# A change to a kernel

A Trainium2 kernel in raw Bass. Each change is traced through the code before it is run; then its result is given, and at the end why.

## The inputs

From the reference program:

~~~python
kernel_name = 'mk_seq_preln_d1_jaxref_r8_5134b7'
~~~

The reference program's inputs, by name, type and shape:

~~~text
L0_attn_x: float32 [4, 1024, 128]
L0_attn_time_decay: float32 [128]
L0_attn_time_mix_k: float32 [1, 1, 128]
L0_attn_time_mix_v: float32 [1, 1, 128]
L0_attn_time_mix_r: float32 [1, 1, 128]
L0_attn_Wk: float32 [128, 128]
L0_attn_Wv: float32 [128, 128]
L0_attn_Wr: float32 [128, 128]
L0_attn_Wo: float32 [128, 128]
L0_attn_ln_g: float32 [128]
L0_attn_ln_b: float32 [128]
L0_ffn_ew: float32 [6, 3]
L0_ffn_act_w: float32 [6]
L0_ffn_We: float32 [20, 128, 128]
L0_ffn_be: float32 [20, 128]
L0_ffn_Wq: float32 [6, 128, 128]
L0_ffn_Wk: float32 [6, 128, 128]
L0_ffn_Wv: float32 [6, 128, 128]
L0_ffn_Wo: float32 [6, 128, 128]
L0_ffn_ln_g: float32 [128]
L0_ffn_ln_b: float32 [128]
~~~

## The kernel

This version passes the check below. Parts that the changes do not touch are left out, as marked.

~~~python
from contextlib import ExitStack
# ... lines 2 to 8 stand in the diff
P = 128
BANK = 512
NODES = 6
MAX_PREV = 5
H = 8
VW = 32
# ... lines 15 to 22 stand in the diff
def ascending_runs(slots):
    runs = []
    for i, part in enumerate(slots):
        if runs and part == runs[-1][1] + runs[-1][2]:
            runs[-1][2] += 1
# ... lines 28 to 30 left out
def node_sources(c):
    first = sum(min(i + 1, MAX_PREV) for i in range(c))
    n = min(c + 1, MAX_PREV)
    return (first + n - 1, first, first + n // 2), (c - n, c - n + n // 2)
def build(nc, x, time_decay, mix_k, mix_v, mix_r, Wk, Wv, Wr, Wo, ln_g, ln_b, ew, act_w, We, be,
          fWq, fWk, fWv, fWo, fln_g, fln_b, out):
    B, S, D = x.shape
    DH = D // H
    NCH = S // P
    NHALF = S // BANK
    CPB = BANK // P
    NR = HG * CPB
    UNITS = NODES * B
    GPU = (H // HG) * NHALF
    UC = GPU * NCH
# ... lines 46 to 52 stand in the diff
    LAST_STEP = STEPS + 2 * NCH
    ctx = ExitStack()
    with ctx:
        def sb(name, shape, dt=F32):
            return ctx.enter_context(nc.sbuf_tensor(name, shape, dt))
        def dram(name, shape, dt=F32):
            return nc.dram_tensor(name, shape, dt, kind="Internal").ap()
        def sem(name):
            return ctx.enter_context(nc.semaphore(name))
        def sems(names):
# ... lines 63 to 81 stand in the diff
        den_pack = sb("den_pack", [P, H * S // P])
        rden_pack = sb("rden_pack", [P, H * S // P])
        w_edge_q = sb("w_edge_q", [P, NODES, D])
        w_q = sb("w_q", [P, NODES, D])
        w_o = sb("w_o", [P, NODES, D])
        w_k_fold = sb("w_k_fold", [P, NODES, D])
        w_v_fold = sb("w_v_fold", [P, NODES, D])
        v_bias = sb("v_bias", [P, NODES, D])
        col = sb("col", [P, 64])
        ident = sb("ident", [P, P])
        carried_col = sb("carried_col", [P, B, 2])
        out_g = sb("out_g", [P, D])
# ... lines 94 to 102 stand in the diff
        rstd = sb("rstd", [P, 2 * B + 1, CPB])
        neg_half = sb("neg_half", [P, CPB])
        mixing = sb("mixing", [P, 6, BANK])
        mixing_xT = sb("mixing_xT", [P, BANK + 1])
        w_time_t = sb("w_time_t", [P, 7, D])
        bank = [ctx.enter_context(nc.psum_tensor(f"bank{i}", [P, BANK], F32)) for i in range(8)]
        ST_BANKS, MAX_BANKS, CTX_BANK, MISC = (0, 1, 2), (3, 4, 5), 6, 7
        p_wt, p_we, p_be, p_fold, p_mt, p_mk, p_mv, p_mr, p_mo, p_mt2 = sems(
            "p_wt p_we p_be p_fold p_mt p_mk p_mv p_mr p_mo p_mt2")
        p_st, p_mx, p_ctx, p_q, p_kh, p_qh, p_v, p_o, p_ft, p_last = sems(
# ... lines 113 to 139 stand in the diff
        raw_wq = we_t[:, 18:18 + NODES, :]
        DMA = 16
        TIME_LOADS = 4 + 1 + 3 + 2
# ... lines 143 to 156 stand in the diff
                      raw[:, :, :].rearrange("p u s -> p (u s)")[:, 0:BANK + 1], own_xT, own_xT, own_xT, own_xT]
        EARLY = 4
        x_nat = [node_ring[:, b, 1, :] for b in range(B)]
        last_y, last_x2, last_den = (mixing_f[:, k * S:(k + 1) * S] for k in range(3))
        td = col[:, C_TD:C_TD + 1].to_broadcast([P, BANK])
        def half_of(hf):
            return slice(hf * BANK, (hf + 1) * BANK)
# ... lines 164 to 167 left out
        MIX_STAGES = 18
        EARLY_AT = ((0, 0), (1, 2), (2, 6), (3, 8))
        WEIGHTS_AT, UNIT0_AT = 8, 2 + MIX_STAGES
        FOLDS_AT = UNIT0_AT + 3 - NODES
        TURNS = 8 + MIX_STAGES + 1
        LATE_AT = ((4, -13), (5, 6), (6, 25), (7, 44))
        def late_stages(s):
            return [(i, s - at) for i, at in LATE_AT if 0 <= s - at < MIX_STAGES]
        def early_stages(t):
# ... lines 177 to 182 stand in the diff
            turns = [0]
            def any_bank():
                turns[0] += 1
                return turns[0] % 4
            def free_bank(i):
# ... lines 188 to 190 left out
            def turn_four(i, srcs, signal):
# ... lines 192 to 194 left out
                done.then_inc(signal, 1)
            def mix(i, k, pick):
# ... lines 197 to 203 left out
                if k in (PROJ_K, PROJ_V, PROJ_R):
# ... lines 205 to 209 left out
                    e.matmul(bk[:, :], w_time_t[:, 2 * n + 1, :], xT[:, 0:BANK], start=False, stop=True).then_inc(
                        (p_mk, p_mv, p_mr)[n], 1)
                    freed[at] = ((a_ek, v_ekv, a_er)[n], i + 1)
                if k == OUT:
# ... lines 214 to 217 left out
                    else:
                        e.wait_ge(g_gate, i + 1 - EARLY)
# ... lines 220 to 310 left out
            def stages(s, half):
                u, r = divmod(s, UC)
                nxt, prev = u + 1, u - 1
# ... lines 314 to 337 left out
            e.wait_ge(d_time, DMA * TIME_LOADS)
# ... lines 339 to 346 left out
            for t in range(TURNS):
# ... lines 348 to 350 left out
                if 0 <= w < 3:
                    if w == 0:
                        e.wait_ge(d_weights, DMA * WEIGHT_LOADS)
# ... lines 354 to 366 left out
                if z == 0:
                    e.wait_ge(a_fold, 1)
# ... lines 369 to 377 left out
            e.wait_ge(a_fold, NODES)
            ring = 0
            for s in range(-LOOKAHEAD, LAST_STEP):
                for j in range(HG):
                    n = HG * s + j
                    if 0 <= s < STEPS:
                        G, chunk = divmod(s, NCH)
                        u, g = divmod(G, GPU)
                        hg, qh = divmod(g, NHALF)
                        h = hg * HG + j
                        i = ST_BANKS[n % 3]
                        if n >= 3:
                            e.wait_ge(a_exp, n - 2)
# ... lines 391 to 409 stand in the diff
                            e.wait_ge(v_mx, ring - 2)
                        elif i in freed:
# ... lines 412 to 419 stand in the diff
                        G = (s + LOOKAHEAD - 1) // NCH
                        if j == 3 and s % NCH == 2 and 0 <= G < GROUPS:
                            i = MAX_BANKS[ring % 3]
                            e.wait_ge(v_mx, ring - 2)
                            e.wait_ge(v_cmb, G + 1)
                            e.transpose(bank[i][0:NR, 0:P], max_col[:, G % 2, :], ident[:, :]).then_inc(p_mx, 1)
                            ring += 1
                z = s - 1
                if 0 <= z < STEPS:
                    G, chunk = divmod(z, NCH)
                    u, g = divmod(G, GPU)
                    hg = g // NHALF
                    e.wait_ge(a_exp, HG * z + HG)
                    if chunk == 0:
# ... lines 434 to 437 left out
                        if G > 0:
                            e.wait_ge(a_cv, G)
# ... lines 440 to 443 left out
        def scalar_program(e):
            def mix(i, k):
# ... lines 446 to 452 left out
                if k == PROJ_K:
                    e.wait_ge(p_mk, i + 1)
                    e.activation(ek, bank[where["k", i]][:, :], ACT.Exp).then_inc(a_ek, 1)
                if k == PROJ_R:
                    e.wait_ge(p_mr, i + 1)
                    e.activation(er, bank[where["r", i]][:, :], ACT.Exp, scale=-1.0).then_inc(a_er, 1)
                if k == DEN and i < EARLY:
                    e.wait_ge(a_er, i + 1)
                    e.activation(er, er, ACT.Copy, bias=1.0).then_inc(a_r1, 1)
                if k == TURN2:
                    e.wait_ge(p_mt2, i + 1)
                    e.activation(node_ring[:, i // 2, 0, half_of(i % 2)], bank[where["turn2", i]][:, :],
                                 ACT.Copy).then_inc(a_node, 1)
            def replicate_bias(c):
# ... lines 467 to 469 left out
                e.activation(we_t[:, 12 + c, :], be_cols[:, ev:ev + 1].to_broadcast([P, P]), ACT.Copy).then_inc(a_rep, 1)
            def fold(c):
# ... lines 472 to 474 left out
                if c == 0:
                    e.wait_ge(d_weights, DMA * WEIGHT_LOADS)
# ... lines 477 to 483 left out
                e.activation(col[:, C_BK + c:C_BK + c + 1], bk[:, 3 * P:3 * P + 1], ACT.Copy, scale=ewk).then_inc(a_fold, 1)
            def evict_q(u, hf):
                c, b = divmod(u, B)
                e.wait_ge(p_q, 2 * u + hf + 1)
                if c == 0:
                    e.wait_ge(d_x2_out[b], DMA * NHALF)
                    e.wait_ge(a_fold, 1)
                elif c < NODES - 1:
                    e.wait_ge(d_spill[b], DMA * c)
                e.activation(node_ring[:, b, (c + 1) % 2, half_of(hf)], bank[where["q", u, hf]][:, :], ACT.Identity,
                             bias=col[:, C_BQ + c:C_BQ + c + 1]).then_inc(a_q, 1)
            def evict_head_k(u, hf):
                c, _ = divmod(u, B)
                e.wait_ge(p_kh, 2 * u + hf + 1)
                if u > 0:
# ... lines 499 to 517 stand in the diff
                if b > 0:
                    e.wait_ge(d_out, DMA * b)
                e.activation(last_y[:, half_of(hf)], bank[MISC][:, :], ACT.Copy).then_inc(a_ft, 1)
            def last_turn(hf):
                e.wait_ge(p_last, 2 * hf + 2)
                if hf == 0:
                    e.wait_ge(d_out, DMA * (B - 1))
                e.activation(last_y[:, half_of(hf)], bank[MISC][:, :], ACT.Copy).then_inc(a_last, 1)
            def stages(s, half):
                u, r = divmod(s, UC)
                nxt, prev = u + 1, u - 1
                if 1 <= nxt < UNITS:
                    k = r - shift_of(nxt)
                    if half == 0:
                        if k in (0, 1):
                            evict_q(nxt, k)
                        if k in (2, 3):
# ... lines 535 to 544 stand in the diff
                    last_turn(0)
                if (s, half) == (STEPS + 6, 0):
                    last_turn(1)
                if half == 1:
                    for i, k in late_stages(s):
                        mix(i, k)
            e.wait_ge(d_time, DMA * TIME_LOADS)
# ... lines 552 to 559 left out
            e.activation(w_time_t[:, 6, :], bk[:, 3 * P:4 * P], ACT.Copy).then_inc(a_wt, 1)
            for t in range(TURNS):
# ... lines 562 to 564 left out
                if 0 <= w < 3:
                    e.wait_ge(p_we, w + 1)
                    e.activation(we_t[:, 4 * w:4 * w + 4, :].rearrange("p n d -> p (n d)"), bank[where["edge", w]][:, :],
                                 ACT.Copy).then_inc(a_we, 1)
                if w == 3:
                    e.wait_ge(p_be, 1)
                    e.activation(be_cols, bank[where["be"]][:, 0:NE], ACT.Copy).then_inc(a_be, 1)
# ... lines 572 to 578 left out
                z = t - UNIT0_AT
                if z == 0:
                    for hf in range(NHALF):
                        evict_head_k(0, hf)
                    for hf in range(NHALF):
                        evict_q(0, hf)
# ... lines 585 to 595 stand in the diff
                    if 0 <= s < STEPS:
                        i = ST_BANKS[n % 3]
                        if n == 0:
                            e.wait_ge(p_mt2, EARLY)
                        if n >= E_SLOTS and (n - E_SLOTS) % HG in (0, 2):
                            e.wait_ge(p_ctx, (n - E_SLOTS) // HG + 1)
                        e.wait_ge(p_st, n + 1)
                        e.activation(e_ring[:, n % E_SLOTS, :], bank[i][:, :], ACT.Exp, scale=EXP_SCALE).then_inc(a_exp, 1)
                    if j % 2:
                        stages(s, j // 2)
                if s > 0 and s % NCH == 0 and s // NCH <= GROUPS:
                    G = s // NCH - 1
                    if G >= 2:
                        e.wait_ge(d_ctx[G % 2], ctx_moves(G - 2))
                    if G - 2 >= LAST * GPU:
                        e.wait_ge(d_last_den, DMA * HG * (G - LAST * GPU))
                    e.wait_ge(p_ctx, NCH * (G + 1))
                    e.activation(raw[:, G % 2, :], bank[CTX_BANK][:, :], ACT.Copy).then_inc(a_cv, 1)
# ... lines 614 to 619 left out
        def vector_program(e):
            own = [0]
            def step(done):
                own[0] += 1
                done.then_inc(v_own, 1)
            def after():
                e.wait_ge(v_own, own[0])
# ... lines 627 to 631 left out
            def inverse(area, of_variance, signal):
# ... lines 633 to 637 left out
                e.tensor_scalar(vareps[:, area, :], meanvar[:, area, :, 1], *of_variance, ALU.mult, ALU.add).then_inc(signal, 1)
# ... lines 639 to 644 left out
            def mix(i, k):
# ... lines 646 to 654 left out
                if k == APPLY:
                    e.wait_ge(g_rs1, i + 1)
                    if i >= EARLY:
                        e.wait_ge(p_mt2, i)
                    apply(y, xs, i).then_inc(v_y, 1)
                if k == TURN:
# ... lines 661 to 664 left out
                    else:
# ... lines 666 to 668 left out
                        e.tensor_copy(xT[:, 0:1], mixing_xTs[i - 1][:, BANK:BANK + 1]).then_inc(v_pad, 1)
                if k == PROJ_V:
                    e.wait_ge(p_mv, i + 1)
                    e.wait_ge(a_ek, i + 1)
                    e.tensor_tensor(ekv, bank[where["v", i]][:, :], ek, ALU.mult).then_inc(v_ekv, 1)
                if k == DEN:
# ... lines 675 to 677 left out
                    e.tensor_tensor_scan(y, td, ek, 0.0 if hf == 0 else keep[0], ALU.mult, ALU.add).then_inc(v_den, 1)
# ... lines 679 to 688 left out
                if k == PRODUCT:
                    if i < EARLY:
                        e.wait_ge(a_r1, i + 1)
                    else:
                        e.wait_ge(g_r1, i - EARLY + 1)
                    e.wait_ge(v_den, i + 1)
                    e.scalar_tensor_tensor(out=er, in0=y, scalar=WKV_EPS, in1=er, op0=ALU.add, op1=ALU.mult).then_inc(v_prod, 1)
# ... lines 696 to 700 left out
                if k == GATE and i < EARLY:
                    e.wait_ge(v_inv, 2 * i + 2)
                    after()
                    e.tensor_tensor(ekv, num, ek, ALU.mult).then_inc(v_gate, 1)
                if k == OUT:
                    e.wait_ge(p_mo, i + 1)
                    e.tensor_tensor(xs, bank[where["out", i]][:, :], xs, ALU.add).then_inc(v_x2, 1)
# ... lines 708 to 712 left out
                if k == APPLY2:
                    e.wait_ge(g_rs2, i + 1)
                    if i >= EARLY:
                        e.wait_ge(g_gate, i - EARLY + 1)
                    apply(num, xs, i).then_inc(v_n2, 1)
            def order_heads():
                e.wait_ge(d_weights, DMA * WEIGHT_LOADS)
                for dst, raw_ in ((w_k_fold, raw_w[:, W_KV:W_KV + NODES, :]), (w_q, raw_wq)):
                    e.tensor_copy(dst[:, :, :].rearrange("p n (d h) -> p n d h", h=H),
                                  raw_.rearrange("p n (h d) -> p n d h", h=H)).then_inc(v_order, 1)
# ... lines 723 to 738 stand in the diff
                bias = v_bias[:, c, :].rearrange("p (o h d) -> p o h d", o=1, h=H).to_broadcast([P, CPB, H, DH])
                if u >= 2:
                    e.wait_ge(p_ctx, UC * (u - 1))
                if u == 1 and hf == 0:
                    e.wait_ge(p_mt2, EARLY)
                if u == 0:
                    e.wait_ge(a_fold, NODES)
# ... lines 746 to 749 left out
            def add_out(u, hf):
# ... lines 751 to 753 left out
                e.tensor_tensor(node, bank[MISC][:, :], node, ALU.add).then_inc(v_oa, 1)
            def final_norm(u, k):
# ... lines 756 to 759 left out
                if k % 3 == 0:
                    e.wait_ge(a_ft, n)
# ... lines 762 to 767 left out
            def last_invert(hf, k):
                den = last_den[:, hf * BANK + k * P:hf * BANK + (k + 1) * P]
                if k == 0:
                    e.wait_ge(d_last_den, DMA * HG * (3 + hf))
                step(e.reciprocal(den, den))
            def last_normalise(hf):
                after()
                e.wait_ge(d_ctx[hf], ctx_moves(LAST * GPU + 2 + hf))
                e.tensor_tensor(ctxT[:, half_of(hf)], ctxT[:, half_of(hf)], last_den[:, half_of(hf)], ALU.mult).then_inc(v_ctx, 1)
            def last_add(hf):
                node = node_ring[:, B - 1, NODES % 2, half_of(hf)]
                e.wait_ge(p_last, 2 * hf + 1)
                e.tensor_tensor(node, bank[MISC][:, :], node, ALU.add).then_inc(v_lo, 1)
            def last_norm(hf, k):
                y = last_y[:, half_of(hf)]
                if k == 0:
                    e.wait_ge(a_last, hf + 1)
# ... lines 785 to 790 left out
            def last_affine(hf):
# ... lines 792 to 799 left out
                e.wait_ge(d_x2_last[hf], DMA)
                e.tensor_tensor(y, y, x2, ALU.add).then_inc(v_z, 1)
            def stages(s, half):
                u, r = divmod(s, UC)
                nxt, prev = u + 1, u - 1
# ... lines 805 to 847 left out
            e.wait_ge(d_time, DMA * TIME_LOADS)
            e.tensor_scalar(col[:, C_OMM:C_OMM + 3], col[:, C_MIX:C_MIX + 3], -1.0, 1.0, ALU.mult, ALU.add).then_inc(v_omm, 1)
# ... lines 850 to 862 left out
                        evict_v(0, hf)
            ring = 0
            for s in range(-LOOKAHEAD, LAST_STEP):
                for j in range(HG):
# ... lines 867 to 873 stand in the diff
                        e.tensor_reduce(max_half[:, G % 2, row, kh:kh + 1], bank[MAX_BANKS[ring % 3]][:, :],
                                        AX_X, ALU.max).then_inc(v_mx, 1)
                        ring += 1
                    if j % 2:
                        stages(s, j // 2)
# ... lines 879 to 888 stand in the diff
                    e.wait_ge(v_mx, ring)
                    e.tensor_reduce(max_col[:, G % 2, :], max_half[:, G % 2, :, :], AX_X, ALU.max).then_inc(v_cmb, 1)
        def negated(G):
            return min(NCH * HG * (G + 1) + HG, NCH * HG * GROUPS) + G + 1
        def gpsimd_program(e):
            latest, counts = [], {}
            def signal(done, to):
                counts[to] = counts.get(to, 0) + 1
                done.then_inc(to, 1)
                latest[:] = [to, counts[to]]
            def step(done):
                signal(done, g_own)
            def after():
                if latest:
                    e.wait_ge(*latest)
# ... lines 904 to 906 left out
            def mix(i, k):
# ... lines 908 to 914 left out
                if k == DEN and i >= EARLY:
                    e.wait_ge(a_er, i + 1)
                    after()
                    signal(e.tensor_scalar(er, er, 1.0, None, ALU.add), g_r1)
                if k == GATE and i >= EARLY:
# ... lines 920 to 950 stand in the diff
                signal(e.tensor_tensor(ctxT[:, :], ctxT[:, :], rden_bc[:, :], ALU.mult), g_norm)
            def affine(u):
                b = u % B
                y3 = last_y.rearrange("p (k c) -> p k c", c=D)
                g3, b3 = (t[:, :].rearrange("p (o c) -> p o c", o=1).to_broadcast([P, NCH, D]) for t in (out_g, out_b))
                e.wait_ge(v_fn, 2 * b + 2)
                after()
                step(e.tensor_tensor(y3, y3, g3, ALU.mult))
                after()
                step(e.tensor_tensor(y3, y3, b3, ALU.add))
                after()
                e.wait_ge(d_x2in, DMA * (b + 1))
                after()
                signal(e.tensor_tensor(last_y, last_y, last_x2, ALU.add), g_out)
# ... lines 965 to 979 stand in the diff
                    if prev // B == NODES - 1:
                        if (r, half) in ((17, 1), (19, 0)):
                            e.wait_ge(v_fvar, 2 * (prev % B) + (r - 17) // 2 + 1)
                            power(2 * B, g_rsf)
# ... lines 984 to 988 left out
                        power(2 * B, g_rsl)
                if half == 1:
                    for i, k in late_stages(s):
                        mix(i, k)
# ... lines 993 to 998 stand in the diff
                            pattern=[[-1, P]], channel_multiplier=1), g_ident)
            after()
            signal(e.memset(v_aug[:, 0, :, :, DH:VW], 1.0), g_vones)
# ... lines 1002 to 1020 stand in the diff
            for s in range(-LOOKAHEAD, LAST_STEP):
                for half in range(2):
                    stages(s, half)
        def sync_program(e):
            def load_x(b):
                e.dma_start(x_nat[b].rearrange("p (k c) -> p k c", c=D),
                            x[b].rearrange("(k p) c -> p k c", p=P)).then_inc(d_x[b], DMA)
            def column(dst, src_):
                e.dma_start(dst, src_.rearrange("(p a) -> p a", a=1)).then_inc(d_time, DMA)
            def spread(dst, src_, n):
                e.dma_start(dst, src_.rearrange("(a n) -> a n", a=1).to_broadcast([P, n])).then_inc(d_weights, DMA)
            def mix(i, k):
                b, hf = divmod(i, 2)
                if k == STAT2:
                    e.wait_ge(v_x2, i + 1)
                    e.dma_start(x2_dram[b, :, hf * CPB:(hf + 1) * CPB, :],
                                xs_of(i).rearrange("p (k c) -> p k c", c=D)).then_inc(d_x2_out[b], DMA)
                if k == TURN2 and hf == 1:
# ... lines 1039 to 1066 stand in the diff
                    return
                node = node_sources(c)[1][which] + 1
                e.wait_ge(d_spill[b], DMA * (node + 1))
                if which == 0:
                    e.wait_ge(p_v, 2 * u)
                else:
                    e.wait_ge(p_kh, 2 * u + 2)
                e.dma_start(src[:, :], node_dram[node, b]).then_inc(d_src, DMA)
            def move_max(G):
# ... lines 1076 to 1088 stand in the diff
                r = G % 2
                e.wait_ge(a_cv, G + 1)
                if g == 0 and u > 0:
                    e.wait_ge(p_o, 2 * u)
                if u == LAST:
                    for j in range(HG):
                        h = hg * HG + j
                        e.dma_start(last_den[h * DH:(h + 1) * DH, half_of(qh)],
                                    raw[j * VW + DH:(j + 1) * VW, r, :]).then_inc(d_last_den, DMA)
                for j in range(HG):
                    h = hg * HG + j
                    e.dma_start(ctxT[h * DH:(h + 1) * DH, half_of(qh)], raw[j * VW:j * VW + DH, r, :]).then_inc(d_ctx[r], DMA)
                if u < LAST:
                    e.dma_start(den_dram[u % 2, hg * HG:(hg + 1) * HG, half_of(qh)], raw[DH:P:VW, r, :]).then_inc(d_ctx[r], DMA)
            def load_den(u):
                for r in range(2):
                    e.wait_ge(d_ctx[r], ctx_moves(u * GPU + 2 + r))
                e.dma_start(den_pack[:, :], den_dram[u % 2].rearrange("h (a s) -> (h a) s", s=H * S // P)).then_inc(d_den_in, DMA)
            def spread_rden(u):
                e.wait_ge(v_rec, u + 1)
                e.dma_start(rden_dram[u % 2].rearrange("h (a s) -> (h a) s", s=H * S // P), rden_pack[:, :]).then_inc(d_rden_out, DMA)
                e.wait_ge(d_rden_out, DMA * (u + 1))
                if u > 0:
                    e.wait_ge(g_norm, u)
                else:
                    e.wait_ge(p_mr, EARLY)
                for h in range(H):
                    e.dma_start(rden_bc[h * DH:(h + 1) * DH, :],
                                rden_dram[u % 2, h:h + 1, :].to_broadcast([DH, S])).then_inc(d_rden_in, DMA)
# ... lines 1118 to 1121 left out
            def load_final_x2(u):
                b = u % B
                if b > 0:
                    e.wait_ge(g_out, b)
                e.dma_start(last_x2.rearrange("p (k c) -> p k c", c=D), x2_dram[b]).then_inc(d_x2in, DMA)
            def store_final(u):
                b = u % B
                e.wait_ge(g_out, b + 1)
                e.dma_start(out[b].rearrange("(k p) c -> p k c", p=P),
                            last_y.rearrange("p (k c) -> p k c", c=D)).then_inc(d_out, DMA)
            def load_last_x2(hf):
                if hf == 0:
                    e.wait_ge(g_out, B - 1)
                e.dma_start(last_x2[:, half_of(hf)].rearrange("p (k c) -> p k c", c=D),
                            x2_dram[B - 1][:, hf * CPB:(hf + 1) * CPB, :]).then_inc(d_x2_last[hf], DMA)
            def store_last(hf):
                e.wait_ge(v_z, hf + 1)
                e.dma_start(out[B - 1, hf * BANK:(hf + 1) * BANK, :].rearrange("(k p) c -> p k c", p=P),
                            last_y[:, half_of(hf)].rearrange("p (k c) -> p k c", c=D)).then_inc(d_out, DMA)
            def stages(s, half):
                u, r = divmod(s, UC)
                nxt, prev = u + 1, u - 1
                if half == 0:
                    if 1 <= nxt < UNITS:
                        k = r - shift_of(nxt)
                        if r == 0:
                            load_source(nxt, 0)
                        if k == 6:
# ... lines 1150 to 1158 stand in the diff
                    if s % NCH == 4 and 0 <= G < GROUPS:
                        move_max(G)
                    G = (s - 9) // NCH
                    if s % NCH == 1 and 0 <= G < GROUPS and G % GPU:
                        move_ctx(G)
                    G = (s - 15) // NCH
                    if s % NCH == 7 and 0 <= G < GROUPS and G % GPU == 0:
# ... lines 1166 to 1190 left out
            for i, w in enumerate((Wk, Wv, Wr, Wo)):
                e.dma_start(raw_w[:, W_TIME + i, :], w).then_inc(d_time, DMA)
# ... lines 1193 to 1200 left out
            e.dma_start(be_rows, be).then_inc(d_weights, DMA)
            for c in range(NODES):
                (eq, ek_, ev), _ = node_sources(c)
                e.dma_start(w_edge_q[:, c, :], We[eq]).then_inc(d_weights, DMA)
                e.dma_start(raw_w[:, WE_KV + c, :], We[ek_]).then_inc(d_weights, DMA)
                e.dma_start(raw_w[:, WE_KV + NODES + c, :], We[ev]).then_inc(d_weights, DMA)
            for dst, w in ((raw_w[:, W_KV:W_KV + NODES, :], fWk), (raw_w[:, W_KV + NODES:W_KV + 2 * NODES, :], fWv),
                           (raw_wq, fWq), (w_o[:, :, :], fWo)):
                e.dma_start(dst, w.rearrange("n i o -> i n o")).then_inc(d_weights, DMA)
# ... lines 1210 to 1213 left out
            for t in range(TURNS):
                for i, k in early_stages(t):
                    mix(i, k)
                z = t - UNIT0_AT
# ... lines 1218 to 1227 stand in the diff
            e.wait_ge(d_out, DMA * (B - 1 + NHALF))
            for b in range(B):
                e.wait_ge(d_spill[b], DMA * (SPILLED + 1))
                e.wait_ge(d_x2_out[b], DMA * NHALF)
            for r in range(2):
                e.wait_ge(d_ctx[r], ctx_moves(GROUPS - 2 + r))
# ... lines 1234 to 1268 left out
~~~

## The check

Each version is built for the chip and then run in the instruction-level simulator with its race detector on. The run must end, and the outputs must be finite and agree with the reference within bounds. A version can fail by a data race, a semaphore race, a deadlock, NaN or inf, wrong values, a read of memory that it has not written, or a refusal by the build. The simulator fills memory that was never written with NaN and refuses most reads of bytes that still belong to an earlier tile. The race detector takes semaphore waits and drains, with what follows from them, as order. Queue order serves between TensorE's matmuls and transposes, except in the row-tile case below; on another engine it does not order a compute instruction's write after an earlier compute instruction's read, whatever the distance. It also counts as data races, when nothing orders them, two engines on one PSUM bank and 32-partition quadrant, reads included; two matmuls from different row tiles of one tiling mode into one bank and quadrant; and two Pool instructions in which different Q7 cores both read or both write the same 16 partitions, the cores being counted from each operand's start partition. A wait on an engine's compute instruction covers its earlier compute instructions. Most reads of SBUF or PSUM bytes last written under another tensor's name are refused, padding included.

## Change 1, to the kernel above

~~~diff
--- before.py
+++ after.py
@@ -2,7 +2,7 @@
 import concourse.bass as bass
 from concourse import mybir
 F32 = mybir.dt.float32
-BF16 = mybir.dt.bfloat16
+F32R = mybir.dt.float32r
 ALU = mybir.AluOpType
 ACT = mybir.ActivationFunctionType
 AX_X = mybir.AxisListType.X
@@ -15,8 +15,8 @@
 HG = P // VW
 LOOKAHEAD = 14
 E_SLOTS = 10
-Q_SLOTS = (0, 1, 2, 0, 1, 0)
-K_SLOTS = (0, 1, 0, 1, 0, 2)
+Q_SLOTS = (0, 1, 0)
+K_SLOTS = (0, 0, 1)
 LN_EPS = 1e-5
 LN_EPS_OUT = 1e-6
 WKV_EPS = 1e-8
@@ -46,7 +46,9 @@
     GROUPS = UNITS * GPU
     STEPS = UNITS * UC
     SPLIT = DH * len(Q_SLOTS)
-    AUG = SPLIT + 3
+    AUG = SPLIT + 2
+    ROWS = P // 2
+    PAIRS = H // 2
     EXP_SCALE = DH ** -0.5
     SPILLED = NODES - 3
     LAST = UNITS - 1
@@ -63,19 +65,20 @@
             return [sem(n) for n in names.split()]
         x2_dram = dram("x2_dram", [B, P, NCH, D])
         node_dram = dram("node_dram", [SPILLED + 1, B, P, S])
-        part_dram = dram("part_dram", [2, 2, 3, P, S], BF16)
-        max_dram = dram("max_dram", [2, 3, NR, P], BF16)
+        part_dram = dram("part_dram", [2, 2, 2, P, S])
         den_dram = dram("den_dram", [2, H, S])
         rden_dram = dram("rden_dram", [2, H, S])
+        with ExitStack() as first:
+            scratch = [first.enter_context(nc.sbuf_tensor(f"scratch{i}", [P, 2, PAIRS * S], F32)) for i in range(2)]
+        q_aug = sb("q_aug", [P, 2, PAIRS, S])
+        k_aug = sb("k_aug", [P, 2, PAIRS, S])
         node_ring = sb("node_ring", [P, B, 2, S])
-        q_aug = sb("q_aug", [P, 2, H, S], BF16)
-        k_aug = sb("k_aug", [P, 2, H, S], BF16)
         e_ring = sb("e_ring", [P, E_SLOTS, BANK])
         v_aug = sb("v_aug", [P, 2, NCH, H, VW])
         src = sb("src", [P, S])
-        q_part = sb("q_part", [P, 3, S], BF16)
-        k_part = sb("k_part", [P, 3, S], BF16)
-        rest = sb("rest", [P, S])
+        q_part = sb("q_part", [P, 2, S])
+        k_part = sb("k_part", [P, 2, S])
+        ones = sb("ones", [2, P])
         raw = sb("raw", [P, 2, BANK])
         ctxT = sb("ctxT", [P, S])
         rden_bc = sb("rden_bc", [P, S])
@@ -94,9 +97,7 @@
         out_b = sb("out_b", [P, D])
         max_half = sb("max_half", [P, 2, NR, 2])
         max_col = sb("max_col", [P, 2, NR])
-        max_neg = sb("max_neg", [NR, 2, P])
-        max_rest = sb("max_rest", [NR, 2, P])
-        max_part = sb("max_part", [NR, 2, 3, P], BF16)
+        max_part = sb("max_part", [NR, 2, 2, P])
         stats = sb("stats", [P, 2 * B + 1, CPB, 6])
         meanvar = sb("meanvar", [P, 2 * B + 1, CPB, 2])
         vareps = sb("vareps", [P, 2 * B + 1, CPB])
@@ -113,27 +114,25 @@
             "p_st p_mx p_ctx p_q p_kh p_qh p_v p_o p_ft p_last")
         a_td, a_wt, a_we, a_be, a_rep, a_fold, a_xT, a_ek, a_er, a_r1, a_node = sems(
             "a_td a_wt a_we a_be a_rep a_fold a_xT a_ek a_er a_r1 a_node")
-        a_exp, a_q, a_k1, a_k2, a_q1, a_q2, a_cv, a_ft, a_last = sems("a_exp a_q a_k1 a_k2 a_q1 a_q2 a_cv a_ft a_last")
+        a_exp, a_q, a_k1, a_q1, a_cv, a_ft, a_last = sems("a_exp a_q a_k1 a_q1 a_cv a_ft a_last")
         v_own, v_omm, v_order, v_var, v_y, v_pad, v_ekv, v_den, v_prod, v_inv, v_gate, v_x2, v_var2, v_n2 = sems(
             "v_own v_omm v_order v_var v_y v_pad v_ekv v_den v_prod v_inv v_gate v_x2 v_var2 v_n2")
         v_mx, v_cmb, v_kr, v_qr, v_v, v_rec, v_oa, v_fvar, v_fn, v_ctx, v_lo, v_lvar, v_z = sems(
             "v_mx v_cmb v_kr v_qr v_v v_rec v_oa v_fvar v_fn v_ctx v_lo v_lvar v_z")
         g_own, g_half, g_ident, g_vones, g_kones, g_rs1, g_rs2, g_rsf, g_rsl, g_r1, g_gate = sems(
             "g_own g_half g_ident g_vones g_kones g_rs1 g_rs2 g_rsf g_rsl g_r1 g_gate")
-        g_k3, g_q3, g_split, g_norm, g_out = sems("g_k3 g_q3 g_split g_norm g_out")
-        d_time, d_weights, d_out, d_src, d_x2in, d_part_q, d_part_k, d_aug = sems(
-            "d_time d_weights d_out d_src d_x2in d_part_q d_part_k d_aug")
+        g_norm, g_out = sems("g_norm g_out")
+        d_time, d_weights, d_out, d_src, d_x2in, d_part_q, d_part_k, d_aug, d_ones = sems(
+            "d_time d_weights d_out d_src d_x2in d_part_q d_part_k d_aug d_ones")
         d_den_in, d_rden_out, d_rden_in, d_last_den = sems("d_den_in d_rden_out d_rden_in d_last_den")
         d_x, d_x2_out, d_spill = ([sem(f"{n}{b}") for b in range(B)] for n in ("d_x", "d_x2_out", "d_spill"))
-        d_max_out, d_max_in, d_ctx, d_x2_last = (
-            [sem(f"{n}{i}") for i in range(2)] for n in ("d_max_out", "d_max_in", "d_ctx", "d_x2_last"))
+        d_max_in, d_ctx, d_x2_last = (
+            [sem(f"{n}{i}") for i in range(2)] for n in ("d_max_in", "d_ctx", "d_x2_last"))
         C_TD, C_MIX, C_OMM, C_LNG, C_LNB = 0, 1, 4, 7, 8
         C_EW, C_ACTW, C_BQ, C_BK = 9, 27, 33, 39
-        q_aug_f = q_aug[:, :, :, :].rearrange("p u h s -> p u (h s)").bitcast(F32)
-        k_aug_f = k_aug[:, :, :, :].rearrange("p u h s -> p u (h s)").bitcast(F32)
-        raw_w = q_aug_f[:, 0, :].rearrange("p (n d) -> p n d", d=D)
+        raw_w = scratch[0][:, 0, :].rearrange("p (n d) -> p n d", d=D)
         WE_KV, W_KV, W_TIME = 0, 2 * NODES, 4 * NODES
-        we_t = k_aug_f[:, 0, :].rearrange("p (n d) -> p n d", d=D)
+        we_t = scratch[1][:, 0, :].rearrange("p (n d) -> p n d", d=D)
         NE = We.shape[0]
         be_rows = we_t[0:NE, 30, :]
         be_cols = we_t[:, 24, 0:NE]
@@ -143,14 +142,14 @@
         WEIGHT_LOADS = 2 + 1 + 3 * NODES + 4 + 2
         AUG_LOADS_K = len(ascending_runs(K_SLOTS))
         AUG_LOADS_Q = len(ascending_runs(Q_SLOTS))
-        AUG_ALL = DMA * (AUG_LOADS_K + AUG_LOADS_Q)
+        AUG_ALL = DMA * 2 * (AUG_LOADS_K + AUG_LOADS_Q)
         def halves(t):
             return [t[:, k * BANK:(k + 1) * BANK] for k in range(t.shape[1] // BANK)]
         e_ring_f = e_ring[:, :, :].rearrange("p n s -> p (n s)")
         mixing_f = mixing[:, :, :].rearrange("p n s -> p (n s)")
         v_aug_1 = v_aug[:, 1, :, :, :].rearrange("p k h d -> p (k h d)")
         own_set = halves(mixing_f)[:5]
-        mixing_sets = [own_set, halves(q_aug_f[:, 1, 0:5 * BANK]), halves(e_ring_f[:, 0:5 * BANK]),
+        mixing_sets = [own_set, halves(scratch[0][:, 1, 0:5 * BANK]), halves(e_ring_f[:, 0:5 * BANK]),
                        halves(v_aug_1) + halves(src)[:1], own_set, own_set, own_set, own_set]
         own_xT = mixing_xT[:, :]
         mixing_xTs = [own_xT, rden_bc[:, 0:BANK + 1], e_ring_f[:, 7 * BANK:8 * BANK + 1],
@@ -177,6 +176,10 @@
             return [(i, t - at) for i, at in EARLY_AT if 0 <= t - at < MIX_STAGES]
         def shift_of(u):
             return 1 if u == 1 else 0
+        def max_tile(t):
+            pair, rest = divmod(t, 4 * CPB)
+            qt, rest = divmod(rest, 4)
+            return 2 * pair + 1 - rest % 2, qt, rest // 2
         where = {}
         def tensor_program(e):
             freed = {}
@@ -391,19 +394,22 @@
                         elif i in freed:
                             e.wait_ge(*freed[i])
                         if j == 0 and chunk == 0:
-                            if G == 0:
-                                e.wait_ge(g_kones, 2)
-                            e.wait_ge(d_max_in[G % 2], DMA * (G // 2 + 1))
-                        e.matmul(bank[i][:, :], k_aug[0:AUG, u % 2, h, chunk * P:(chunk + 1) * P],
-                                 q_aug[0:AUG, u % 2, h, half_of(qh)], start=True, stop=True).then_inc(p_st, 1)
+                            if g == 0 and u < 2:
+                                e.wait_ge(d_ones, DMA * 2 * (u + 1))
+                            e.wait_ge(d_max_in[G % 2], DMA * HG * (G // 2 + 1))
+                        first = (h % 2) * ROWS
+                        e.matmul(bank[i][:, :],
+                                 k_aug[first:first + AUG, u % 2, h // 2, chunk * P:(chunk + 1) * P].bitcast(F32R),
+                                 q_aug[first:first + AUG, u % 2, h // 2, half_of(qh)].bitcast(F32R),
+                                 start=True, stop=True).then_inc(p_st, 1)
                     m = HG * (s + LOOKAHEAD) + j
                     if m < GROUPS * NCH * HG:
                         G, t = divmod(m, NCH * HG)
                         u, g = divmod(G, GPU)
                         hg, qh = divmod(g, NHALF)
-                        row, kh = divmod(t, NHALF)
-                        hj, qt = divmod(row, CPB)
+                        hj, qt, kh = max_tile(t)
                         h = hg * HG + hj
+                        first = (h % 2) * ROWS
                         q0 = qh * BANK + qt * P
                         i = MAX_BANKS[ring % 3]
                         if ring >= 3:
@@ -412,8 +418,9 @@
                             e.wait_ge(*freed[i])
                         if t == 0 and g == 0:
                             e.wait_ge(d_aug, AUG_ALL * (u + 1))
-                        e.matmul(bank[i][:, :], q_aug[0:SPLIT, u % 2, h, q0:q0 + P],
-                                 k_aug[0:SPLIT, u % 2, h, half_of(kh)], start=True, stop=True).then_inc(p_mx, 1)
+                        e.matmul(bank[i][:, :], q_aug[first:first + SPLIT, u % 2, h // 2, q0:q0 + P].bitcast(F32R),
+                                 k_aug[first:first + SPLIT, u % 2, h // 2, half_of(kh)].bitcast(F32R),
+                                 start=True, stop=True).then_inc(p_mx, 1)
                         ring += 1
                     if j % 2:
                         stages(s, j // 2)
@@ -499,19 +506,13 @@
                     e.wait_ge(d_part_k, DMA * u)
                 else:
                     e.wait_ge(a_fold, 1)
-                e.activation(k_part[:, 0, half_of(hf)], bank[where["kh", u, hf]][:, :], ACT.Identity,
+                e.activation(k_part[:, 0, half_of(hf)].bitcast(F32R), bank[where["kh", u, hf]][:, :], ACT.Identity,
                              bias=col[:, C_BK + c:C_BK + c + 1]).then_inc(a_k1, 1)
             def evict_head_q(u, hf):
                 e.wait_ge(p_qh, 2 * u + hf + 1)
                 if u > 0:
                     e.wait_ge(d_part_q, DMA * u)
-                e.activation(q_part[:, 0, half_of(hf)], bank[where["qh", u, hf]][:, :], ACT.Copy).then_inc(a_q1, 1)
-            def second_k(u, hf):
-                e.wait_ge(v_kr, 2 * u + hf + 1)
-                e.activation(k_part[:, 1, half_of(hf)], rest[:, half_of(hf)], ACT.Copy).then_inc(a_k2, 1)
-            def second_q(u, hf):
-                e.wait_ge(v_qr, 2 * u + hf + 1)
-                e.activation(q_part[:, 1, half_of(hf)], rest[:, half_of(hf)], ACT.Copy).then_inc(a_q2, 1)
+                e.activation(q_part[:, 0, half_of(hf)].bitcast(F32R), bank[where["qh", u, hf]][:, :], ACT.Copy).then_inc(a_q1, 1)
             def final_turn(u, hf):
                 b = u % B
                 e.wait_ge(p_ft, 2 * b + hf + 1)
@@ -535,10 +536,6 @@
                             evict_head_k(nxt, k - 2)
                         if k in (5, 6):
                             evict_head_q(nxt, k - 5)
-                    if k == 4:
-                        second_k(nxt, half)
-                    if k == 7:
-                        second_q(nxt, half)
                 if 0 <= prev < LAST and half == 0 and prev // B == NODES - 1 and r in (15, 16):
                     final_turn(prev, r - 15)
                 if (s, half) == (STEPS, 0):
@@ -585,11 +582,6 @@
                 if z == 2:
                     for hf in range(NHALF):
                         evict_head_q(0, hf)
-                    for hf in range(NHALF):
-                        second_k(0, hf)
-                if z == 4:
-                    for hf in range(NHALF):
-                        second_q(0, hf)
             for s in range(-LOOKAHEAD, LAST_STEP):
                 for j in range(HG):
                     n = HG * s + j
@@ -723,16 +715,13 @@
             def rest_k(u, hf):
                 c, _ = divmod(u, B)
                 e.wait_ge(a_k1, 2 * u + hf + 1)
-                if u > 0:
-                    e.wait_ge(g_q3, 2 * u)
-                e.scalar_tensor_tensor(out=rest[:, half_of(hf)], in0=bank[where["kh", u, hf]][:, :],
+                e.scalar_tensor_tensor(out=k_part[:, 1, half_of(hf)].bitcast(F32R), in0=bank[where["kh", u, hf]][:, :],
                                        scalar=col[:, C_BK + c:C_BK + c + 1], in1=k_part[:, 0, half_of(hf)],
                                        op0=ALU.add, op1=ALU.subtract).then_inc(v_kr, 1)
             def rest_q(u, hf):
                 e.wait_ge(a_q1, 2 * u + hf + 1)
-                e.wait_ge(g_k3, 2 * u + 2)
-                e.tensor_tensor(rest[:, half_of(hf)], bank[where["qh", u, hf]][:, :], q_part[:, 0, half_of(hf)],
-                                ALU.subtract).then_inc(v_qr, 1)
+                e.tensor_tensor(q_part[:, 1, half_of(hf)].bitcast(F32R), bank[where["qh", u, hf]][:, :],
+                                q_part[:, 0, half_of(hf)], ALU.subtract).then_inc(v_qr, 1)
             def evict_v(u, hf):
                 c, _ = divmod(u, B)
                 k0 = hf * CPB
@@ -867,7 +856,8 @@
                     m = HG * (s + LOOKAHEAD) + j
                     if m < GROUPS * NCH * HG:
                         G, t = divmod(m, NCH * HG)
-                        row, kh = divmod(t, NHALF)
+                        hj, qt, kh = max_tile(t)
+                        row = hj * CPB + qt
                         if t == 0 and G >= 2:
                             e.wait_ge(v_cmb, G - 1)
                         e.wait_ge(p_mx, ring + 1)
@@ -879,10 +869,14 @@
                         G = (s + LOOKAHEAD - 1) // NCH
                         if j == 3 and s % NCH == 2 and 0 <= G < GROUPS:
                             if G >= 2:
-                                e.wait_ge(g_split, G - 1)
+                                e.wait_ge(d_max_in[G % 2], DMA * HG * (G // 2))
                             e.wait_ge(p_mx, ring + 1)
-                            e.tensor_scalar(max_neg[:, G % 2, :], bank[MAX_BANKS[ring % 3]][0:NR, 0:P], -1.0, None,
-                                            ALU.mult).then_inc(v_mx, 1)
+                            high, low = (max_part[:, G % 2, i, :] for i in range(2))
+                            rows = bank[MAX_BANKS[ring % 3]][0:NR, 0:P]
+                            step(e.tensor_scalar(high.bitcast(F32R), rows, -1.0, None, ALU.mult))
+                            after()
+                            e.scalar_tensor_tensor(out=low.bitcast(F32R), in0=rows, scalar=-1.0, in1=high, op0=ALU.mult,
+                                                   op1=ALU.subtract).then_inc(v_mx, 1)
                             ring += 1
                 G = (s + LOOKAHEAD) // NCH
                 if s % NCH == 1 and G < GROUPS:
@@ -920,31 +914,6 @@
                     e.wait_ge(v_inv, 2 * i + 2)
                     after()
                     signal(e.tensor_tensor(ekv, num, ek, ALU.mult), g_gate)
-            def third_k(u, hf):
-                e.wait_ge(a_k2, 2 * u + hf + 1)
-                after()
-                signal(e.tensor_tensor(k_part[:, 2, half_of(hf)], rest[:, half_of(hf)], k_part[:, 1, half_of(hf)],
-                                ALU.subtract), g_k3)
-            def third_q(u, hf):
-                e.wait_ge(a_q2, 2 * u + hf + 1)
-                after()
-                signal(e.tensor_tensor(q_part[:, 2, half_of(hf)], rest[:, half_of(hf)], q_part[:, 1, half_of(hf)],
-                                ALU.subtract), g_q3)
-            def split_max(G):
-                r = G % 2
-                p = [max_part[:, r, i, :] for i in range(3)]
-                neg, left = max_neg[:, r, :], max_rest[:, r, :]
-                if G >= 2:
-                    e.wait_ge(d_max_out[r], DMA * (G // 2))
-                e.wait_ge(v_mx, negated(G))
-                after()
-                step(e.tensor_copy(p[0], neg))
-                after()
-                step(e.tensor_tensor(left, neg, p[0], ALU.subtract))
-                after()
-                step(e.tensor_copy(p[1], left))
-                after()
-                signal(e.tensor_tensor(p[2], left, p[1], ALU.subtract), g_split)
             def normalise(u):
                 e.wait_ge(d_rden_in, DMA * H * (u + 1))
                 after()
@@ -965,15 +934,6 @@
             def stages(s, half):
                 u, r = divmod(s, UC)
                 nxt, prev = u + 1, u - 1
-                if 1 <= nxt < UNITS:
-                    k = r - shift_of(nxt)
-                    if k == 4:
-                        third_k(nxt, half)
-                    if k == 7:
-                        third_q(nxt, half)
-                G = (s + LOOKAHEAD - 2) // NCH
-                if half == 0 and s % NCH == 3 and 0 <= G < GROUPS:
-                    split_max(G)
                 if 0 <= prev < LAST:
                     if half == 0 and r == 11:
                         normalise(prev)
@@ -993,6 +953,8 @@
             after()
             signal(e.memset(neg_half[:, :], -0.5), g_half)
             after()
+            signal(e.memset(ones[:, :], 1.0), g_kones)
+            after()
             step(e.memset(ident[:, :], 0.0))
             after()
             signal(e.affine_select(out=ident[:, :], in_=ident[:, :], compare_op=ALU.not_equal, fill=1.0, base=0,
@@ -1002,19 +964,6 @@
             for t in range(TURNS):
                 for i, k in early_stages(t):
                     mix(i, k)
-                z = t - UNIT0_AT
-                if z == -2:
-                    after()
-                    signal(e.memset(k_aug[SPLIT:AUG, 1, :, :].rearrange("p h s -> p (h s)"), 1.0), g_kones)
-                if z == 2:
-                    for hf in range(NHALF):
-                        third_k(0, hf)
-                if z == 4:
-                    for hf in range(NHALF):
-                        third_q(0, hf)
-            e.wait_ge(a_fold, NODES)
-            after()
-            signal(e.memset(k_aug[SPLIT:AUG, 0, :, :].rearrange("p h s -> p (h s)"), 1.0), g_kones)
             e.wait_ge(p_mt2, EARLY)
             after()
             signal(e.memset(v_aug[:, 1, :, :, DH:VW], 1.0), g_vones)
@@ -1039,28 +988,36 @@
                     e.wait_ge(a_node, i + 1)
                     e.dma_start(node_dram[0, b], node_ring[:, b, 0, :]).then_inc(d_spill[b], DMA)
             def store_k(u):
-                e.wait_ge(g_k3, 2 * u + 2)
+                e.wait_ge(v_kr, 2 * u + 2)
                 if u >= 2:
                     e.wait_ge(d_aug, AUG_ALL * (u - 1))
                 e.dma_start(part_dram[u % 2, 1].rearrange("p r s -> r p s"), k_part[:, :, :]).then_inc(d_part_k, DMA)
             def store_q(u):
-                e.wait_ge(g_q3, 2 * u + 2)
+                e.wait_ge(v_qr, 2 * u + 2)
                 e.dma_start(part_dram[u % 2, 0].rearrange("p r s -> r p s"), q_part[:, :, :]).then_inc(d_part_q, DMA)
-            def load_aug(u, side):
+            def load_aug(u, side, parity):
                 aug, slots = ((q_aug, Q_SLOTS), (k_aug, K_SLOTS))[side]
-                if side == 1:
-                    e.wait_ge(d_part_k, DMA * (u + 1))
-                else:
-                    e.wait_ge(d_part_q, DMA * (u + 1))
-                if u == 0:
-                    e.wait_ge(a_fold, NODES)
-                if u == 1:
-                    e.wait_ge(p_mt2, EARLY)
-                if u >= 2:
-                    e.wait_ge(p_st, HG * UC * (u - 1))
+                if parity == 0:
+                    if side == 1:
+                        e.wait_ge(d_part_k, DMA * (u + 1))
+                        if u == 0:
+                            e.wait_ge(a_fold, NODES)
+                        if u == 1:
+                            e.wait_ge(p_mt2, EARLY)
+                        if u >= 2:
+                            e.wait_ge(p_st, HG * UC * (u - 1))
+                    else:
+                        e.wait_ge(d_part_q, DMA * (u + 1))
+                first = parity * ROWS
                 for slot, p, n in ascending_runs(slots):
-                    e.dma_start(aug[slot * DH:(slot + n) * DH, u % 2, :, :],
-                                part_dram[u % 2, side, p:p + n].rearrange("p (d h) s -> (p d) h s", h=H)).then_inc(d_aug, DMA)
+                    e.dma_start(aug[first + slot * DH:first + (slot + n) * DH, u % 2, :, :],
+                                part_dram[u % 2, side, p:p + n].rearrange("p (d r o) s -> o (p d) r s", r=PAIRS, o=2)[parity]
+                                ).then_inc(d_aug, DMA)
+            def load_ones(buffer):
+                for parity in range(2):
+                    first = parity * ROWS + SPLIT
+                    e.dma_start(k_aug[first:first + 2, buffer, :, :].rearrange("p r (t s) -> p (r t) s", s=P),
+                                ones[:, :].rearrange("p (o s) -> p o s", o=1).to_broadcast([2, PAIRS * NCH, P])).then_inc(d_ones, DMA)
             def load_source(u, which):
                 c, b = divmod(u, B)
                 if c == 0:
@@ -1076,13 +1033,14 @@
                 u, g = divmod(G, GPU)
                 hg, qh = divmod(g, NHALF)
                 r = G % 2
-                e.wait_ge(g_split, G + 1)
-                e.dma_start(max_dram[r].rearrange("i n s -> n i s"), max_part[:, r, :, :]).then_inc(d_max_out[r], DMA)
-                e.wait_ge(d_max_out[r], DMA * (G // 2 + 1))
+                e.wait_ge(v_mx, negated(G))
                 if u >= 2 and g == 0:
                     e.wait_ge(p_st, HG * UC * (u - 1))
-                e.dma_start(q_aug[SPLIT:AUG, u % 2, hg * HG:(hg + 1) * HG, half_of(qh)],
-                            max_dram[r].rearrange("i (h t) s -> i h (t s)", h=HG)).then_inc(d_max_in[r], DMA)
+                for j in range(HG):
+                    h = hg * HG + j
+                    first = (h % 2) * ROWS + SPLIT
+                    e.dma_start(q_aug[first:first + 2, u % 2, h // 2, half_of(qh)].rearrange("i (t s) -> t i s", s=P),
+                                max_part[j * CPB:(j + 1) * CPB, r, :, :]).then_inc(d_max_in[r], DMA)
             def move_ctx(G):
                 u, g = divmod(G, GPU)
                 hg, qh = divmod(g, NHALF)
@@ -1150,9 +1108,10 @@
                             store_k(nxt)
                         if k == 8:
                             store_q(nxt)
-                        if k == 9:
-                            load_aug(nxt, 0)
-                            load_aug(nxt, 1)
+                        if k in (8, 9):
+                            load_aug(nxt, 1, k - 8)
+                        if k in (11, 12):
+                            load_aug(nxt, 0, k - 11)
                         if r == 23:
                             load_source(nxt, 1)
                     G = (s + LOOKAHEAD - 3) // NCH
@@ -1218,10 +1177,15 @@
                 if z == 2:
                     store_k(0)
                 if z == 3:
-                    load_aug(0, 1)
+                    for parity in range(2):
+                        load_aug(0, 1, parity)
+                    load_ones(0)
                 if z == 4:
                     store_q(0)
-                    load_aug(0, 0)
+                    for parity in range(2):
+                        load_aug(0, 0, parity)
+            e.wait_ge(p_mt2, EARLY)
+            load_ones(1)
             for s in range(-LOOKAHEAD, LAST_STEP):
                 for half in range(2):
                     stages(s, half)
~~~

### Trace

**Step 1, the diff in order.**
- Constants: BF16 becomes F32R; Q_SLOTS and K_SLOTS get three entries. With D=128, H=8, DH=16: SPLIT=48, AUG=50, ROWS=64, PAIRS=4.
- Buffers: part_dram is fp32 with 2 parts, and max_dram goes. `scratch` is opened and closed before q_aug/k_aug. q_part and k_part have 2 fp32 parts. `rest`, max_neg and max_rest go, `ones` [2,128] comes, and max_part is fp32.
- Semaphores: a_k2, a_q2, g_k3, g_q3, g_split and d_max_out go; d_ones comes.
- Views raw_w, we_t and mixing set 1 move to scratch. AUG_ALL's formula gains a factor 2.
- TensorE: max_tile order, row start 0 or 64, fp32r operands, waits on d_ones and d_max_in.
- ScalarE: second_k and second_q go.
- VectorE: rest_k and rest_q write part 1; the negation becomes a high/low split.
- Pool: third_*, split_max and the k_aug memsets go; a memset of ones comes.
- Sync: store, load_aug by parity, load_ones, and move_max straight from SBUF to SBUF.

**Step 2, space and aliasing.** q_aug is 2·4·1024·4 = 32 KiB, as before. The parts gain 4 KiB, `rest` frees 4 KiB, max_neg/max_rest free 2 KiB, and ones and max_part add about 1 KiB: no growth. scratch[i] has the size of the tensor that takes its place. Are scratch bytes read under the q_aug name? Matmuls read rows first..first+49 only. Rows 0-47 come from load_aug, 48-49 of k from load_ones, and 48-49 of q from move_max. Overwriting scratch half 0 follows `e.wait_ge(a_fold, NODES)`, and half 1 follows `e.wait_ge(p_mt2, EARLY)`, both on the sync queue before the writers. Closed, so far as the printed consumers show.

**Step 3, slots and counts.** K_SLOTS (0,0,1) gives runs [0,0,1],[1,0,2]; Q_SLOTS (0,1,0) gives [0,0,2],[2,0,1]. Four runs times two parities is 8 DMAs, and AUG_ALL = 16·2·4 = 128 matches. Products are hi·hi, lo·hi, hi·lo, with only lo·lo dropped. In `"p (d r o) s -> o (p d) r s"` the p stride is 128·S and d's is 8·S with 16 values, so (p d) merges; head = 2r+o agrees with h//2 and h%2.
Can unit 1's d_aug increments serve unit 0's wait for 128? The sync queue reaches unit 1's loads (s about 9) only after move_max(0) at s=-4, which waits v_mx 37. That needs PE past its d_aug wait. Closed.

**Step 4, removed waits.** g_q3 and g_k3 guarded `rest`, which is gone. k_part[:,1] of unit u is written after a_k1, and evict_head_k waits `d_part_k, DMA * u`, so the earlier store has read it. The q side is alike through d_part_q. store_k now waits v_kr 2u+2, and part 0 is covered through a_k1 inside rest_k. These hold.

**Step 5, the max path.** t runs 0..31: pair 0..1, qt 0..3, rest 0..3, covering every (hj, qt, kh) once. The negation gives one v_mx as before, so negated(0) = 32+4+1 = 37 still stands. `after()` lies between high's write and its read. Reuse of max_part waits d_max_in[G%2] ≥ 64·(G//2); each group makes four DMAs, 64. Group G+2's DMAs cannot start before that wait has passed, so d_max_in is unambiguous.

**Step 6, row tiles.** Heads alternate between rows 0-49 and 64-113. Does a bank receive two row tiles unordered? Bank reuse waits v_mx ring-2 or a_exp n-2, each of which means the earlier product has been read; the first uses go through `freed`. Nothing is left open there in the printed lines.

**Step 7, move_max's destination.** `q_aug[...].rearrange("i (t s) -> t i s", s=P)` puts t, an element step, in dim 0 and i, a partition step, in dim 1. The Trainium skill, on DMA, says that an SBUF-side pattern stepping partitions in a later dim builds and runs but lands inside one partition's row, the partition being taken from dim 0 only. On silicon this is suspect. Whether the simulator follows flat addressing is not shown in the printed lines, so it remains a second danger.

**Step 8, ones.** load_ones has no wait on g_kones. Is the memset ordered before the DMA read? Pool runs it before its mixing work, with `after()` between. Sync's TURN2 waits a_node, which waits p_mt2; APPLY2 before that waits g_rs2, a Pool signal after the memset. The PE link from v_n2 is left out, but the chain is plain, and order is sound.

**Step 9, d_ones.** load_ones(0) issues two DMAs, at z == 3, each `.then_inc(d_ones, DMA)`: 32 in all. After the turns come `e.wait_ge(p_mt2, EARLY)` and `load_ones(1)`, two more on the same semaphore, 64 in all. PE waits at g==0, u=0 for `DMA * 2 * (u + 1)` = 32, and at u=1 for 64.
Is load_ones(0) known to have landed before load_ones(1) is issued? The sole waits on d_ones are PE's. The first stands at n=0 (s=0), after LOOKAHEAD steps. Between the two calls sync waits on v_qr, d_part_q and p_mt2, perhaps others in left-out lines; p_mt2 concerns the early mixing, and d_part_q counts other DMAs. None is a wait on `d_ones`.
So, to the race detector, 32 may be reached by a mixture of buffer 0's and buffer 1's increments. Same queue does not help: the skill's DMA page states that completion is not FIFO per issuing engine, and that two DMAs in flight sharing a semaphore let a partial wait pass early.

**Step 10, does other code keep such increments apart?** ScalarE waits `d_last_den, DMA * HG * (G - LAST * GPU)` before a_cv lets later groups move; d_max_in, d_ctx and d_x2_last are split in two. d_ones has no such separation. For u=1 the wait is the full 64 and sound; only the 32 fails.

**Step 11, weighing.** Counts, splits and PSUM order hold. To the race detector the d_ones wait for 32 can be met by increments of either load, since no wait orders those increments. The destination in step 7 is the rival, as a refusal or misplaced data, but depends on unseen behaviour. The forecast is a semaphore race on d_ones.

Verdict before the run: it fails with a semaphore race (chance of passing: 17 in 100).

### Result

The version was refused by the build.

~~~text
AssertionError: Cannot rearrange SBTensorHandle or PSumTensorHandle across different partitions
  line 1213, in _: sync_program(e)
  line 1191, in sync_program: stages(s, half)
  line 1119, in stages: move_max(G)
  line 1042, in move_max: e.dma_start(q_aug[first:first + 2, u % 2, h // 2, half_of(qh)].rearrange("i (t s) -> t i s", s=P),
~~~

## Trying a fix

Step 7: the refused rearrange at line 1042 is the one that puts partition rows first:first + 2 behind t. A DRAM hop through max_dram does the regrouping, leaving q_aug's partitions leading. Step 9's d_ones overlap is mended too, by waiting for 32 before load_ones(1).

~~~diff
--- before.py
+++ after.py
@@ -67,4 +67,5 @@
         node_dram = dram("node_dram", [SPILLED + 1, B, P, S])
         part_dram = dram("part_dram", [2, 2, 2, P, S])
+        max_dram = dram("max_dram", [2, 2, NR, P])
         den_dram = dram("den_dram", [2, H, S])
         rden_dram = dram("rden_dram", [2, H, S])
@@ -127,6 +128,6 @@
         d_den_in, d_rden_out, d_rden_in, d_last_den = sems("d_den_in d_rden_out d_rden_in d_last_den")
         d_x, d_x2_out, d_spill = ([sem(f"{n}{b}") for b in range(B)] for n in ("d_x", "d_x2_out", "d_spill"))
-        d_max_in, d_ctx, d_x2_last = (
-            [sem(f"{n}{i}") for i in range(2)] for n in ("d_max_in", "d_ctx", "d_x2_last"))
+        d_max_out, d_max_in, d_ctx, d_x2_last = (
+            [sem(f"{n}{i}") for i in range(2)] for n in ("d_max_out", "d_max_in", "d_ctx", "d_x2_last"))
         C_TD, C_MIX, C_OMM, C_LNG, C_LNB = 0, 1, 4, 7, 8
         C_EW, C_ACTW, C_BQ, C_BK = 9, 27, 33, 39
@@ -1035,4 +1036,6 @@
                 r = G % 2
                 e.wait_ge(v_mx, negated(G))
+                e.dma_start(max_dram[r].rearrange("i n s -> n i s"), max_part[:, r, :, :]).then_inc(d_max_out[r], DMA)
+                e.wait_ge(d_max_out[r], DMA * (G // 2 + 1))
                 if u >= 2 and g == 0:
                     e.wait_ge(p_st, HG * UC * (u - 1))
@@ -1040,6 +1043,6 @@
                     h = hg * HG + j
                     first = (h % 2) * ROWS + SPLIT
-                    e.dma_start(q_aug[first:first + 2, u % 2, h // 2, half_of(qh)].rearrange("i (t s) -> t i s", s=P),
-                                max_part[j * CPB:(j + 1) * CPB, r, :, :]).then_inc(d_max_in[r], DMA)
+                    e.dma_start(q_aug[first:first + 2, u % 2, h // 2, half_of(qh)],
+                                max_dram[r, :, j * CPB:(j + 1) * CPB, :].rearrange("i t s -> i (t s)")).then_inc(d_max_in[r], DMA)
             def move_ctx(G):
                 u, g = divmod(G, GPU)
@@ -1186,4 +1189,5 @@
                         load_aug(0, 0, parity)
             e.wait_ge(p_mt2, EARLY)
+            e.wait_ge(d_ones, DMA * 2)
             load_ones(1)
             for s in range(-LOOKAHEAD, LAST_STEP):
~~~

Both DMA sides now have shapes [16, 2, 128] and [2, 512], with partitions leading in SBUF. Four loads keep d_max_in at 64 per group. VectorE's d_max_in wait also protects max_dram and max_part from reuse, since each load follows its store's full count. Two semaphores and a small DRAM tensor are added. The remaining risk is a fault that the refusal hid, in the fp32r operands, accuracy or an unseen order. Chance of passing: 66 in 100.

The patched version passed the check.

The run confirms that the build accepts a regrouping through DRAM and that the patched version passes the check; it was not run on a chip. The patch cures the refusal. It gives up the direct SBUF to SBUF move, one part of the change. DMAs of one row and 128 columns each could keep it, with `d_max_in` recounted. No run tested the `d_ones` wait alone; one semaphore per buffer would also serve there.

## Why change 1 failed

The builder's rule, from the message, is that an SBUF or PSUM handle may not be rearranged "across different partitions". Before the change the regrouping was done on DRAM handles, `max_dram[r].rearrange("i n s -> n i s")` for the store and `"i (h t) s -> i h (t s)"` for the load, and `q_aug[SPLIT:AUG, ...]` kept its partitions first, with no rearrange.

On a chip. The build refuses this version, so no program exists and nothing reaches a chip.

The trace in hindsight. Step 7 quoted the right expression and saw that a partition step lands in dim 1, but left it a "second danger". It leaned on the skill's DMA page, which says that such a pattern builds and runs; this rearrange never gets so far, since the builder asserts. The step then looked to the simulator's addressing and did not ask whether the expression can be formed at all. The SBUF rearranges that the change adds elsewhere, as in `load_ones`, keep `p` first, while reordered dims, as in `"p r s -> r p s"`, appear on DRAM tensors such as `part_dram`.

Step 11 ranked a race above this. A refusal while building precedes any race, so the order was wrong. The race of step 9 was never put to the race detector on its own. By the code it stands: the increments of `load_ones(1)` are ordered neither after PE's wait for 32 nor after the increments of `load_ones(0)` that it counts. The patched version orders them after the latter.

To carry over. When a change replaces a trip through DRAM with a direct SBUF to SBUF DMA, check that every rearrange on an SBUF tensor leaves its partition dim first; a reordering legal on the DRAM side can be refused there. When the repair splits the DMA, recount every wait on its semaphore; when it brings the DRAM trip back, check that the load waits for the store and that the buffer is not reused before the load has landed.
